# A change to a kernel

A Trainium2 kernel in raw Bass. Each change is traced through the code before it is run; then its result is given, and at the end why.

## The inputs

From the reference program:

~~~python
kernel_name = 'mk_sandwich_d1_jaxref_r8_30a805'
_drawn_inputs = setup_inputs
def setup_inputs(seed: int=0):
    np.random.seed(seed)
    _w = jnp.asarray
    def _L0_attn_setup():
        import jax, jax.numpy as jnp
        import numpy as np
        import math
        D_MODEL = 256
        N_HEADS = 16
        D_HEAD = D_MODEL // N_HEADS
        key = jax.random.key(seed)
        ks = jax.random.split(key, 6)
        B, S, D = (4, 256, D_MODEL)
        scale = 1.0 / math.sqrt(D)
        x = jax.random.normal(ks[0], (B, S, D), dtype=jnp.float32)
        Wq = jax.random.normal(ks[1], (D, D), dtype=jnp.float32) * scale
        Wk = jax.random.normal(ks[2], (D, D), dtype=jnp.float32) * scale
        Wv = jax.random.normal(ks[3], (D, D), dtype=jnp.float32) * scale
        Wo = jax.random.normal(ks[4], (D, D), dtype=jnp.float32) * scale
        bo = jax.random.normal(ks[5], (D,), dtype=jnp.float32) * 0.01
        return {'x': x, 'Wq': Wq, 'Wk': Wk, 'Wv': Wv, 'Wo': Wo, 'bo': bo}
    _L0_attn_in = _L0_attn_setup()
    def _L0_ffn_setup():
        import jax, jax.numpy as jnp
        import numpy as np
        B, S, D, H = (4, 256, 256, 1024)
        def fwht(x):
            orig_shape = x.shape
            n = orig_shape[-1]
            x = x.reshape(-1, n)
            h = 1
            while h < n:
                xb = x.reshape(-1, n // (2 * h), 2, h)
                a = xb[:, :, 0, :]
                b = xb[:, :, 1, :]
                x = jnp.stack([a + b, a - b], axis=2).reshape(-1, n)
                h *= 2
            scale = jnp.asarray(1.0 / np.sqrt(n), dtype=x.dtype)
            return (x * scale).reshape(orig_shape)
        key = jax.random.key(seed)
        kx, k1, k2, k3 = jax.random.split(key, 4)
        x = jax.random.normal(kx, (B, S, D), dtype=jnp.float32)
        W1 = jax.random.normal(k1, (H, D), dtype=jnp.float32) * (1.0 / np.sqrt(D))
        W2 = jax.random.normal(k2, (D, H), dtype=jnp.float32) * (1.0 / np.sqrt(H))
        W3 = jax.random.normal(k3, (H, D), dtype=jnp.float32) * (1.0 / np.sqrt(D))
        return {'x': x, 'W1': W1, 'W2': W2, 'W3': W3}
    _L0_ffn_in = _L0_ffn_setup()
    _d = {'L0_attn_x': _L0_attn_in['x'], 'L0_attn_Wq': _L0_attn_in['Wq'], 'L0_attn_Wk': _L0_attn_in['Wk'], 'L0_attn_Wv': _L0_attn_in['Wv'], 'L0_attn_Wo': _L0_attn_in['Wo'], 'L0_attn_bo': _L0_attn_in['bo'], 'L0_ffn_W1': _L0_ffn_in['W1'], 'L0_ffn_W2': _L0_ffn_in['W2'], 'L0_ffn_W3': _L0_ffn_in['W3']}
    _x0 = _d['L0_attn_x']
    _d['L0_attn_x'] = jax.random.normal(jax.random.fold_in(jax.random.key(seed), 1), (4, 1024, 256), dtype=_x0.dtype)
    del _x0
    return _d
def setup_inputs(seed=0):
    import zlib
    import numpy as np
    out = dict(_drawn_inputs(seed))
    spreads = {}
    factors = {}
    for name, (base, spread) in spreads.items():
        noise = np.random.default_rng([zlib.crc32(name.encode()), seed]).standard_normal(out[name].shape)
        drawn = base * np.exp(spread * noise) if base else spread * noise
        out[name] = jnp.asarray(drawn.astype(out[name].dtype))
    for name, factor in factors.items():
        out[name] = (out[name] * factor).astype(out[name].dtype)
    return out
~~~

## The kernel

This version passes the check below. Parts that the changes do not touch are left out, as marked.

~~~python
from contextlib import ExitStack
import concourse.bass as bass
from concourse import mybir
F32 = mybir.dt.float32
F32R = mybir.dt.float32r
BF16 = mybir.dt.bfloat16
ALU = mybir.AluOpType
ACT = mybir.ActivationFunctionType
AX = mybir.AxisListType
P = 128
B, S, D, H = 4, 1024, 256, 1024
HEADS, DH = 16, 16
HG = 4
KC = D // P
QT = 256
NQ = B * S // QT
NT = B * HEADS // HG
NF = H // P
EPS = 1e-5
SCALE = 0.25
# ... lines 21 to 38 left out
        self.halves = halves
        self.read = {halves.get(u, at): u for at, u in uses.items()}
        self.hi = {u[1]: 2 * at[0] + at[1] + 2 for at, u in uses.items() if u[0] == "ffn"}
# ... lines 42 to 61 left out
TAIL = Plan(
    {(0, 0): ("attn", 0), (0, 1): ("ffn", 0), (1, 0): ("ffn", 1), (1, 1): ("ffn", 2), (2, 0): ("ffn", 3), (2, 1): ("ffn", 4),
     (3, 0): ("ffn", 5), (3, 1): ("ffn", 6), (4, 0): ("ffn", 7), (4, 1): ("ln2T", 0), (5, 0): ("down", 0), (5, 1): ("down", 1)},
    {},
    {"reciprocals": (1, 1), "normalise_o": (4, 1), "oc_hi": (5, 0), "oc_lo": (5, 1),
# ... lines 67 to 75 stand in the diff
    return EARLY if not wo_stage else FULL if front else LATE
def uses_of(second, maxima, front, wo_stage, ffn_stage):
    has = {("maxT", 1): second, ("maxT", 0): maxima, "lnT": front, "qk": front, "v": front, "attn": wo_stage, "ln2T": wo_stage,
           "ffn": ffn_stage, "down": ffn_stage}
    uses = plan_of(second, maxima, front, wo_stage or ffn_stage).uses
    return {u: at for at, u in uses.items() if has.get(u, has.get(u[0]))}
def tile_of(kind, j, t):
    return {"lnT": t + 5, "qk": t + 5, "v": t + 5, "maxT": t + 1 - j, "attn": t - 4, "ln2T": t - 4, "ffn": t - 5, "down": t - 5}[kind]
# ... lines 84 to 89 stand in the diff
    return q0, CH * (c + 1) - q0
def piece(k):
# ... lines 92 to 94 left out
    return p, i, r, k0, w, k0 + w == P * (i + 1)
def each_body(body):
# ... lines 97 to 109 stand in the diff
                    order.extend(((kind, j, tile_of(kind, j, t)), 1) for (kind, j), at in uses.items() if at == (s, spot))
    each_body(body)
    banks, former, last = {}, {}, {b: (-1, None) for b in range(RING)}
    for n, (use, count) in enumerate(order):
# ... lines 114 to 120 left out
def block(nc, x, wqT, wkT, wvT, woT, bo, w1T, w3T, w2T, had, ident, upper, out):
    ctx = ExitStack()
    with ctx:
        def sb(name, shape, dt=F32):
            return ctx.enter_context(nc.sbuf_tensor(name, shape, dt))
        def sem(name):
            return ctx.enter_context(nc.semaphore(name))
        qk_dram = nc.dram_tensor("qk_scratch", [B, 4, P, 3, S], F32).ap()
        o_dram = nc.dram_tensor("o_scratch", [B, 2, HEADS, 32, CH], F32).ap()
        r_dram = nc.dram_tensor("r_scratch", [NQ, HEADS, QT], F32).ap()
        identF = sb("identF", [P, P])
# ... lines 132 to 136 left out
        wqk = [sb(f"wqk_{n}", [P, KC, 2 * D], F32R) for n in ("hi", "lo")]
        wv = [sb(f"wv_{n}", [P, KC, D], F32R) for n in ("hi", "lo")]
        wo = [sb(f"wo_{n}", [P, KC, D], F32R) for n in ("hi", "lo")]
        bo_r = [sb(f"bo_{n}", [P, D], F32R) for n in ("hi", "lo")]
        ones = sb("ones", [P, P], F32R)
        w13 = [sb(f"w13_{n}", [P, 2, KC, H], F32R) for n in ("hi", "lo")]
        w2 = [sb(f"w2_{n}", [P, NF, D], F32R) for n in ("hi", "lo")]
        xa = sb("xa", [P, 2, D])
        xn = sb("xn", [P, 2, D])
        xT = [sb(f"xT_{n}", [P, KC, QT], F32R) for n in ("hi", "lo")]
        qk = [sb(f"qk_{n}", [P, 4, QT], F32R) for n in ("hi", "lo")]
        v_all = sb("v_all", [P, 2 * S // P, D])
        Qs = [sb(f"Qs{i}", [P, 2, S], F32R) for i in range(2)]
        Ks = [sb(f"Ks{i}", [P, 2, S], F32R) for i in range(2)]
        Vg = [sb(f"Vg{i}", [P, S // P, HG, 32]) for i in range(2)]
# ... lines 152 to 160 left out
        oT = [sb(f"oT_{n}", [P, KC, QT], F32R) for n in ("hi", "lo")]
# ... lines 162 to 165 left out
        nT = [sb(f"nT_{n}", [P, KC, QT], F32R) for n in ("hi", "lo")]
        hh = [sb(f"hh_{n}", [P, NF, QT], F32R) for n in ("hi", "lo")]
# ... lines 168 to 173 left out
        flat = work[:].rearrange("p a q -> p (a q)")
        raw_q, raw_k, raw_v = (raw[:, i * 512:(i + 1) * 512].rearrange("p (k n) -> p k n", k=KC) for i in range(3))
        hadF, upF, bo_row = On[:, 0, 0:P], On[:, 0, P:2 * P], On[0:1, 1, 0:D]
        raw_wo = raw[:, 1536:2048].rearrange("p (k n) -> p k n", k=KC)
        raw_w2 = raw[:, 2048:4096].rearrange("p (c n) -> p c n", c=NF)
        had_a = flat[:, 0:2048].rearrange("p (c n) -> p c n", c=NF)
# ... lines 180 to 185 stand in the diff
        Rp = ctx.enter_context(nc.psum_tensor("Rp", [P, RING, 512], F32))
        def bank(*use):
            return Rp[:, BANKS[use][0], :]
        def bank2(*use):
            return bank(*use).rearrange("p (j d) -> p j d", j=2)
        def pair(*use):
# ... lines 192 to 201 stand in the diff
        lo_set = sem("lo_set")
        had_done = sem("had_done")
        had_out = sem("had_out")
        fly = sem("fly")
        w2_hi = sem("w2_hi")
# ... lines 207 to 218 stand in the diff
        vg_set = sem("vg_set")
        m_full, m_red = sem("m_full"), sem("m_red")
        m_all, m_hi, m_cat, m_T, m_row = (sem(n) for n in ("m_all", "m_hi", "m_cat", "m_T", "m_row"))
        mrow_in = [sem(f"mrow_in{c}") for c in range(2)]
        s_full, exp_done = sem("s_full"), sem("exp_done")
        p_masked = sem("p_masked")
        pv_done = sem("pv_done")
        o_copy = sem("o_copy")
        o_out = [sem(f"o_out{c}") for c in range(2)]
        dn_in, rd_out, rb_in, xc_in, oc_in = (sem(n) for n in ("dn_in", "rd_out", "rb_in", "xc_in", "oc_in"))
        c_dr, c_on, c_ohi, c_olo, c_attn, c_raw, c_an, c_x1, c_xn2 = (
            sem(n) for n in ("c_dr", "c_on", "c_ohi", "c_olo", "c_attn", "c_raw", "c_an", "c_x1", "c_xn2"))
# ... lines 231 to 237 left out
        def after(s, n):
            return n + LEAD if any(s is l for l in led) else n
        x_rows = x.rearrange("b (q j p) d -> (b q) p j d", j=2, p=P)
# ... lines 241 to 243 left out
        def _(sp):
            def load_xa(a):
                sp.wait_ge(a_xn, after(a_xn, a))
                sp.dma_start(xa[:], x_rows[a % NQ]).then_inc(xa_in, 16)
            def store_qk(a):
                sp.wait_ge(a_qkhi, after(a_qkhi, 2 * a + 2))
                sp.wait_ge(a_qklo, after(a_qklo, 2 * a + 2))
                cols = bass.ds((a % 4) * QT, QT)
# ... lines 252 to 265 stand in the diff
                    for half in range(2):
                        rows = bass.ds((g % 2) * 64 + (2 * p + half) * DH, DH)
                        sp.dma_start(dst[par][64 * half:64 * half + 48, p, n * CH:(n + 1) * CH].bitcast(F32),
                                     qk_dram[(t // 4) % B, kind + g // 2, rows, :, n * CH:(n + 1) * CH]
                                     .rearrange("r s q -> (r s) q"))\
                            .then_inc(stacked[par][part][p], 16)
# ... lines 272 to 287 left out
            def load_o(c):
# ... lines 289 to 292 left out
                for k in range(KC):
                    sp.dma_start(oc[:, k, :], o_dram[c // 4, q // 2, 8 * k:8 * k + 8, 0:DH,
                                                     bass.ds((q % 2) * QT, QT)]).then_inc(oc_in, 16)
            def spread_reciprocals(c):
# ... lines 297 to 300 left out
                for k in range(KC):
                    sp.dma_start(rb[:, k, :], r_dram[c, 8 * k:8 * k + 8].rearrange("h (o t) -> h o t", o=1)
                                 .to_broadcast([8, DH, QT])).then_inc(rb_in, 16)
            def store_y(c):
# ... lines 305 to 320 stand in the diff
                    fetch(t - 3)
                if ffn_stage and not second and t > 16:
# ... lines 323 to 329 stand in the diff
                if maxima:
                    maxima_rows(t + 1, (par + 1) % 2, 0)
                if second and maxima:
                    stack(t + 2, par, "K0")
                if second and t >= 3:
# ... lines 335 to 371 stand in the diff
            for n in range(2):
# ... lines 373 to 379 stand in the diff
                sp.wait_ge(o, after(o, 16 * NT))
        @blk.tensor
        def _(pe):
            def split_products(dst, left, right, lcols, rcols, k_chunks, stop=True):
                n = 0
                for lh, rh in ((0, 0), (0, 1), (1, 0)):
                    for k in range(k_chunks):
                        mm = nc.tensor.matmul(dst, left[lh][:, k, lcols], right[rh][:, k, rcols],
                                              start=(n == 0), stop=stop and n == 3 * k_chunks - 1)
                        n += 1
                return mm
# ... lines 391 to 395 left out
            def wait_for_banks(*use):
                for before in FORMER[use]:
                    s, n = read(*before)
                    pe.wait_ge(s, after(s, n))
            def x_part(kind, j, i, n):
                if i == 0:
                    wait_for_banks(kind, j, n)
                half = bank(kind, j, n)[:, i * QT:(i + 1) * QT]
                a = c = f = n
                if kind == "lnT":
# ... lines 406 to 425 stand in the diff
                        return
                    pe.wait_ge(m_cat, 2 * n + j + 1)
                    nc.tensor.matmul(half[0:32, 0:P], mcat[:, j].rearrange("p h n i -> p (h n i)").bitcast(F32),
                                     identF[:], start=True, stop=True).then_inc(m_T, 1)
                    return
                elif kind == "attn":
# ... lines 432 to 435 left out
                    for n in range(2):
                        mm = nc.tensor.matmul(half, ones[:], bo_r[n][:], start=False, stop=(n == 1))
# ... lines 438 to 481 left out
            def scores(t, par, s, p):
                c, kb = STEPS[s]
                q0, n = span(s)
                if kb == 0 and p == 0:
                    pe.wait_ge(mrow_in[c], after(mrow_in[c], 64 * (t + 1)))
                wait_for_banks("score", 2 * s + p, t)
                for half in range(2):
                    lo = 64 * half
                    mm = nc.tensor.matmul(pair("score", 2 * s + p, t)[:, half, 0:n], Ks[par][lo:lo + 50, p, kb * P:(kb + 1) * P],
                                          Qs[par][lo:lo + 50, p, q0:q0 + n], start=True, stop=True)
                mm.then_inc(s_full, 1)
            def pv(t, par, s):
                c, kb = STEPS[s]
                _, n = span(s)
                if s == 0:
                    pe.wait_ge(vg_set, after(vg_set, t + 1))
                if kb == 0:
                    pe.wait_ge(o_copy, after(o_copy, 2 * t + c))
                if diagonal(s):
                    pe.wait_ge(p_masked, 8 * t + kb + 1)
                else:
                    pe.wait_ge(exp_done, after(exp_done, 2 * NS * t + 2 * s + 2))
                for h in range(HG):
# ... lines 505 to 510 stand in the diff
                    for (kind, j), at in uses.items():
# ... lines 512 to 520 stand in the diff
                            mask_piece(t + 1, 2 * s + place)
# ... lines 522 to 548 stand in the diff
                    pe.wait_ge(lo_set, 5)
                    pe.wait_ge(w13_set, 4)
                body(t, *rest)
            each_body(bodies)
        @blk.scalar
        def _(act):
            def copy(dst, src, **kw):
                return nc.scalar.activation(dst, src, ACT.Copy, **kw)
            def x_reader(kind, j, n, reused=True):
                whole, halves = bank(kind, j, n), bank2(kind, j, n)
# ... lines 559 to 572 stand in the diff
                        act.wait_ge(vg_set, after(vg_set, a - 4))
                    copy(v_all[:, bass.ds(2 * (a % 8), 2), :], halves).then_inc(a_vout, 1)
                elif kind == "maxT":
                    act.wait_ge(m_T, after(m_T, 2 * u + j + 1))
                    act.wait_ge(mrow_in[j], after(mrow_in[j], 64 * u))
                    copy(mrow[:, j, :], whole[0:32, 0:P]).then_inc(m_row, 1)
                elif kind == "attn":
                    act.wait_ge(c_attn, after(c_attn, c + 1))
                    act.wait_ge(c_x1, after(c_x1, c))
                    copy(an, halves).then_inc(c_raw, 1)
# ... lines 583 to 600 left out
            def normalise(n, tile, count, s_nmr, done):
                act.wait_ge(s_nmr, count + 1)
                for i in range(2):
                    last = nc.scalar.activation(tile[:, i, :], tile[:, i, :], ACT.Identity, bias=nmr[:, n, i:i + 1],
                                                scale=rs[:, n, i:i + 1])
                last.then_inc(done, 1)
            def exps(t, s, p):
                _, n = span(s)
                act.wait_ge(s_full, after(s_full, 2 * NS * t + 2 * s + p + 1))
                if p == 0:
                    act.wait_ge(pv_done, after(pv_done, NS * t + s - 1))
                nc.scalar.activation(Pt[:, s % 2, 2 * p:2 * p + 2, 0:n], pair("score", 2 * s + p, t)[:, :, 0:n], ACT.Exp,
                                     scale=SCALE).then_inc(exp_done, 1)
            def copy_o(t, c):
# ... lines 615 to 632 stand in the diff
                        if wo_stage and second and (s, place) == plan.places["oc_hi"]:
                            act.wait_ge(c_on, after(c_on, c + 1))
                            copy(oT[0][:], oc).then_inc(c_ohi, 1)
# ... lines 636 to 639 left out
                        if second and s == 5 and place == 0:
                            copy_o(t, 0)
                        for spot in (0,) if place == 0 else (1, 2):
# ... lines 643 to 654 stand in the diff
                    normalise(3, yr, t - 5, f_nmr, f_yn)
            act.wait_ge(proj_in, 48)
# ... lines 657 to 673 stand in the diff
            def minus_hi(dst, src, hi):
                return nc.vector.tensor_tensor(dst, src, hi.bitcast(F32), ALU.subtract)
            def stats(n, src, k, s_st, s_mv, s_ve):
# ... lines 677 to 685 left out
                nc.vector.tensor_scalar(ve[:, n, :], mv[:, n, :, 1], EPS, None, ALU.add).then_inc(s_ve, 1)
            def apply_ln(n, dst, src, done):
                for i in range(2):
                    last = nc.vector.tensor_scalar(dst[:, i, :], src[:, i, :], mv[:, n, i, 0:1], rs[:, n, i:i + 1],
                                                   ALU.subtract, ALU.mult)
                last.then_inc(done, 1)
            def front_stats(a, early=False):
                if not early:
                    dve.wait_ge(xa_in, 16 * (a - 4))
# ... lines 695 to 702 stand in the diff
                  .then_inc(done, 1)
            def stats_y(f):
# ... lines 705 to 713 left out
            def oc_lo(c):
                dve.wait_ge(c_ohi, c + 1)
                minus_hi(oT[1][:], oc, oT[0][:]).then_inc(c_olo, 1)
            def x_reader(kind, j, n):
                whole, halves = bank(kind, j, n), bank2(kind, j, n)
# ... lines 719 to 730 stand in the diff
                        .then_inc(c_lo, 1)
                elif kind == "ffn":
# ... lines 733 to 802 left out
                    shift(3, f_rs, f + 1, f_nmr)
            nc.vector.memset(mhalf[:], -0.5)
# ... lines 805 to 835 stand in the diff
            def rstd(n, s_ve, s_rs, k):
                pool.wait_ge(s_ve, k + 1)
                nc.gpsimd.tensor_tensor(rs[:, n, :], ve[:, n, :], mhalf[:], ALU.pow).then_inc(s_rs, 1)
            def place_v(t, par, quarters):
# ... lines 840 to 842 left out
                src = v_all[:, bass.ds(8 * ((t // 4) % 2), 8), bass.ds(64 * (t % 4), 64)]\
                    .rearrange("p k (h d) -> p k h d", h=HG)
                nc.gpsimd.tensor_copy(Vg[par][:, :, :, 0:DH], src).then_inc(vg_set, 1)
            def mask(t, s):
                pool.wait_ge(exp_done, after(exp_done, 2 * NS * t + 2 * s + 2))
                nc.gpsimd.tensor_tensor(spare_p[0:1, s + 1:s + 2], spare_p[0:1, 0:1], spare_p[0:1, 0:1],
                                        ALU.add)
                v = Pt[:, s % 2, :, 0:P]
                nc.gpsimd.affine_select(out=v, in_=v, compare_op=ALU.is_ge, fill=0.0, base=0,
                                        pattern=[[0, HG], [1, P]], channel_multiplier=-1).then_inc(p_masked, 1)
            def add_y(f):
                pool.wait_ge(f_yn, f + 1)
                pool.wait_ge(y_out, after(y_out, 16 * f))
                nc.gpsimd.tensor_tensor(yo, yr, x1[f % 2], ALU.add).then_inc(f_y, 1)
            def hidden_lo(f, j):
                pool.wait_ge(f_hi, 8 * f + j + 1)
                if j == 0:
# ... lines 860 to 865 stand in the diff
                for s in range(NS):
                    if front and s == 1 and not (t == -1):
                        rstd(0, a_ve, a_rs, t + 5)
                    if wo_stage and s == plan.places["x1"]:
# ... lines 870 to 872 left out
                        nc.gpsimd.tensor_tensor(x1[c % 2], an, xc, ALU.add).then_inc(c_x1, 1)
                    if ffn_stage:
                        for j in plan.lo_before.get(s, ()):
# ... lines 876 to 883 stand in the diff
                        rstd(3, f_ve, f_rs, y)
# ... lines 885 to 898 stand in the diff
                        add_y(y)
                if t == 20:
# ... lines 901 to 920 stand in the diff
    import concourse.bacc as bacc
    from concourse.bass_utils import run_bass_kernel_spmd
    n = np.arange(P)
    had = np.ones((1, 1), np.float32)
    while had.shape[0] < P:
        had = np.block([[had, had], [had, -had]])
# ... lines 927 to 936 left out
    for name, a in arrays.items():
        a = np.ascontiguousarray(a)
        feeds[f"in_{name}"] = a
        args.append(nc.dram_tensor(f"in_{name}", a.shape, mybir.dt.from_np(a.dtype), kind="ExternalInput").ap())
# ... lines 941 to 944 left out
~~~

## The check

Each version is built for the chip and then run in the instruction-level simulator with its race detector on. The run must end, and the outputs must be finite and agree with the reference within bounds. A version can fail by a data race, a semaphore race, a deadlock, NaN or inf, wrong values, a read of memory that it has not written, or a refusal by the build. The simulator fills memory that was never written with NaN and refuses most reads of bytes that still belong to an earlier tile.

## Change 1, to the kernel above

~~~diff
--- before.py
+++ after.py
@@ -67,9 +67,11 @@
      "stats_an": (0, 1), "rstd_an": 1, "shift_an": (1, 0), "an": (1, 1), "x1": 3, "stats_x1": (2, 1), "rstd_x1": 3, "xn2": (3, 0),
      "stats_y": (0, 0), "rstd_y": 0, "shift_y": (0, 1), "norm_y": (1, 0), "y": 1},
     {2: (0,), 3: (1, 2), 4: (3, 4), 5: (5, 6), 6: (7,)}, {})
+W13_AT = [(1, 4), (1, 7), (2, 5), (3, 4)]
 LAST = {"normalise_o": (10, 1), "oc_hi": (11, 0), "oc_lo": (11, 1)}
 NONE = {"normalise_o": None, "oc_hi": None, "oc_lo": None}
-FRONT_USES = [("lnT", 0), ("v", 0), ("qk", 0), ("qk", 1)]
+FRONT = [("lnT", 0, 0), ("lnT", 0, 1)] + [use for a in range(4) for use in
+                                          ([("qk", 0, a), ("qk", 1, a), ("v", 0, a)] + [("lnT", 0, a + 2)] * (a < 2))]
 def plan_of(second, maxima, front, wo_stage):
     if not (second or maxima):
         return TAIL
@@ -84,6 +86,14 @@
 def diagonal(s):
     c, kb = STEPS[s]
     return kb >= 4 * c
+def scored(t, s):
+    if t == -1:
+        return (0, s - 8) if s >= 8 else None
+    return (t, s) if t < NT and (t or s >= 4) else None
+def valued(t, s):
+    if t == -1:
+        return (0, s - 9) if s >= 9 else None
+    return (t, s - 1) if t < NT and s and (t or s > 4) else None
 def span(s):
     c, kb = STEPS[s]
     q0 = max(CH * c, P * kb)
@@ -97,13 +107,16 @@
     for t in range(-1, 21):
         body(t, t % 2, 0 <= t < NT, t < NT - 1, t <= 10, 4 <= t <= 19, t >= 5)
 def ring_of_banks():
-    order = [((kind, j, a), 1) for a in range(4) for kind, j in FRONT_USES] + [(("had", n, 0), 2) for n in range(2)]
+    order = [(use, 1) for use in FRONT]
     def body(t, par, second, maxima, front, wo_stage, ffn_stage):
         uses = uses_of(second, maxima, front, wo_stage, ffn_stage)
         for s in range(NS):
+            if (t, s) == (-1, 4):
+                order.extend((("had", n, 0), 2) for n in range(2))
             for place in range(2):
-                if second:
-                    order.append((("score", 2 * s + place, t), 2))
+                u = scored(t, s)
+                if u:
+                    order.append((("score", 2 * u[1] + place, u[0]), 2))
                 if maxima:
                     order.append((("max", 2 * s + place, t + 1), 2))
                 for spot in (0,) if place == 0 else (1, 2):
@@ -180,6 +193,14 @@
         had_b = flat[:, 2048:4096].rearrange("p (c n) -> p c n", c=NF)
         x_early = flat[:, 1536:4096].rearrange("p (q j d) -> p q j d", q=5, j=2)
         raw_w13 = flat.rearrange("p (m k n) -> p m k n", m=2, k=KC)
+        def front_xn(a):
+            return x_early[:, a] if a < 4 else xn
+        def front_xT(a):
+            return nT if a in (1, 3) else xT
+        def front_qk(a, j):
+            if a < 4:
+                return [hh[h][:, 2 * a:2 * a + 2, :] if j else qk[h][:, 2 * (a % 2):2 * (a % 2) + 2, :] for h in range(2)]
+            return [qk[h][:, 2 * j:2 * j + 2, :] for h in range(2)]
         def w13_part(half, t):
             return w13[half][:].rearrange("p m k n -> p (m k n)")[:, bass.ds(1024 * t, 1024)]
         Vp = ctx.enter_context(nc.psum_tensor("Vp", [P, 512], F32))
@@ -192,10 +213,11 @@
             b, c = BANKS[use]
             return Rp[:, b:c + 1, :]
         consts_in = sem("consts_in")
+        rest_in = sem("rest_in")
         proj_in = sem("proj_in")
         w2_in = sem("w2_in")
         w13_in = sem("w13_in")
-        small_set = sem("small_set")
+        small_set, ones_set = sem("small_set"), sem("ones_set")
         spare_set = sem("spare_set")
         bf_set = sem("bf_set")
         hi_set = sem("hi_set")
@@ -207,12 +229,13 @@
         w2_set = sem("w2_set")
         w13_hi = sem("w13_hi")
         w13_set = sem("w13_set")
-        x_first, x_rest = sem("x_first"), sem("x_rest")
+        x_in = [sem(f"x_in{a}") for a in range(5)]
         xa_in = sem("xa_in")
         a_st, a_mv, a_ve, a_rs, a_xn = (sem(n) for n in ("a_st", "a_mv", "a_ve", "a_rs", "a_xn"))
         a_T, a_hi, a_lo = sem("a_T"), sem("a_hi"), sem("a_lo")
         a_qk, a_qkhi, a_qklo = sem("a_qk"), sem("a_qkhi"), sem("a_qklo")
-        qk_out = sem("qk_out")
+        qk_first = [sem(f"qk_first{a}") for a in range(4)]
+        qk_rest, qk_out = sem("qk_rest"), sem("qk_out")
         a_v, a_vout = sem("a_v"), sem("a_vout")
         stacked = [{part: [sem(f"stacked{n}_{part}{p}") for p in range(2)] for part in ("Q0", "K0", "Q1", "K1")}
                    for n in range(2)]
@@ -252,14 +275,26 @@
                 for half, m0_, m1_, slot in ((0, 0, 4, 0), (1, 0, 2, 1), (0, 0, 2, 2), (0, 2, 4, 1), (1, 2, 4, 2)):
                     sp.dma_start(qk_dram[a // 4, m0_:m1_, :, slot, cols].rearrange("m p t -> p m t"),
                                  qk[half][:, m0_:m1_, :].bitcast(F32)).then_inc(qk_out, 16)
+            def store_front(a, j):
+                sp.wait_ge(a_qkhi, after(a_qkhi, 2 * a + j + 1))
+                sp.wait_ge(a_qklo, after(a_qklo, 2 * a + j + 1))
+                cols = bass.ds(a * QT, QT)
+                hi, lo = (half[:].bitcast(F32) for half in front_qk(a, j))
+                for part, m, slot in ((hi, slice(j, 4, 2), 0), (lo[:, 0], j, 1), (hi[:, 0], j, 2), (hi[:, 1], j + 2, 1),
+                                      (lo[:, 1], j + 2, 2)):
+                    rows = qk_dram[0, m, :, slot, cols]
+                    sp.dma_start(rows.rearrange("m p t -> p m t") if slot == 0 else rows, part)\
+                        .then_inc(qk_rest if j else qk_first[a], 16)
             def stack(t, par, part, stored=None):
                 if t < 2:
-                    sp.wait_ge(small_set, 1)
+                    sp.wait_ge(ones_set, t + 1)
                 else:
+                    if t < 4:
+                        sp.wait_ge(qk_rest, 80 * 4)
                     scored = {"Q0": 8, "K0": 16, "Q1": 2 * NS, "K1": 2 * NS}[part]
                     sp.wait_ge(s_full, after(s_full, 2 * NS * (t - 2) + scored))
-                if stored is not None:
-                    sp.wait_ge(qk_out, after(qk_out, 80 * stored))
+                if stored is not None and stored > 4:
+                    sp.wait_ge(qk_out, after(qk_out, 80 * (stored - 4)))
                 g, n = t % 4, int(part[1])
                 dst, kind = (Qs, 0) if part[0] == "Q" else (Ks, 2)
                 for p in range(2):
@@ -305,16 +340,15 @@
                 sp.wait_ge(f_y, after(f_y, c + 1))
                 sp.dma_start(out_rows[c], yo).then_inc(y_out, 16)
             def body(t, par, second, maxima, front, wo_stage, ffn_stage):
-                if t == -1:
-                    sp.wait_ge(qk_out, after(qk_out, 80 * 4))
-                    for part in ("Q0", "K0", "Q1", "K1"):
-                        stack(0, 0, part)
                 def fetch(c):
                     load_denominators(c)
                     load_o(c)
                     spread_reciprocals(c)
                 if second:
                     maxima_rows(t, par, 1)
+                if t == 0:
+                    store_front(2, 1)
+                    store_front(3, 1)
                 if front:
                     load_xa(t + 6)
                 if wo_stage and not second and t < 19:
@@ -323,7 +357,7 @@
                     store_y(t - 6)
                 if second and maxima:
                     stack(t + 2, par, "Q0", t + 4 if front else NQ)
-                if front:
+                if front and t >= 0:
                     store_qk(t + 5)
                 if second:
                     store_o(t, 0)
@@ -335,37 +369,52 @@
                     if t == 3:
                         sp.wait_ge(w13_set, 1)
                     fetch(t - 3)
-                if maxima and not second:
-                    for part in ("Q0", "K0"):
-                        stack(t + 2, par, part, 4)
-                if maxima:
+                if t == -1:
+                    for part in ("Q0", "K0", "K1", "Q1"):
+                        stack(1, 1, part)
+                    store_qk(4)
+                    store_front(0, 1)
+                    store_front(1, 1)
+                if maxima and second:
                     stack(t + 2, par, "K1", t + 6 if front else NQ)
                     stack(t + 2, par, "Q1")
+                if t == 0:
+                    sp.wait_ge(w2_set, 1)
+                    for m, src in enumerate((w1T, w3T)):
+                        sp.dma_start(raw_w13[:, m], src.rearrange("(k p) n -> p k n", p=P)).then_inc(w13_in, 16)
                 if second:
                     store_o(t, 1)
                 if ffn_stage and second:
                     store_y(t - 5)
             for s in led:
                 sp.sem_inc(s, LEAD)
-            sp.dma_start(x_early[:, 0], x_rows[0]).then_inc(x_first, 16)
-            for dst, src in ((raw_q, wqT), (raw_k, wkT), (raw_v, wvT)):
+            def load_early(a):
+                sp.dma_start(x_early[:, a], x_rows[a]).then_inc(x_in[a], 16)
+            load_early(0)
+            sp.dma_start(identF[:], ident).then_inc(consts_in, 16)
+            for dst, src in ((raw_q, wqT), (raw_k, wkT)):
                 sp.dma_start(dst, src.rearrange("(k p) n -> p k n", p=P)).then_inc(proj_in, 16)
-            for dst, src in ((identF[:], ident), (hadF, had), (upF, upper),
-                             (raw_wo, woT.rearrange("(k p) n -> p k n", p=P)),
+            load_early(1)
+            sp.dma_start(raw_v, wvT.rearrange("(k p) n -> p k n", p=P)).then_inc(proj_in, 16)
+            for a in range(2, 5):
+                load_early(a)
+            for dst, src in ((hadF, had), (upF, upper), (raw_wo, woT.rearrange("(k p) n -> p k n", p=P)),
                              (bo_row, bo.rearrange("(o n) -> o n", o=1))):
-                sp.dma_start(dst, src).then_inc(consts_in, 16)
-            for a in range(1, 5):
-                sp.dma_start(x_early[:, a], x_rows[a]).then_inc(x_rest, 16)
+                sp.dma_start(dst, src).then_inc(rest_in, 16)
+            store_front(0, 0)
+            store_front(1, 0)
+            for a in range(2):
+                sp.wait_ge(qk_first[a], 80)
+            stack(0, 0, "Q0")
+            stack(0, 0, "K0")
+            store_front(2, 0)
+            store_front(3, 0)
             sp.dma_start(raw_w2, w2T.rearrange("(c p) n -> p c n", p=P)).then_inc(w2_in, 16)
-            for a in range(0, 4):
-                store_qk(a)
-            def bodies(t, *rest):
-                body(t, *rest)
-                if t == -1:
-                    sp.wait_ge(w2_set, 1)
-                    for m, src in enumerate((w1T, w3T)):
-                        sp.dma_start(raw_w13[:, m], src.rearrange("(k p) n -> p k n", p=P)).then_inc(w13_in, 16)
-            each_body(bodies)
+            for a in range(2, 4):
+                sp.wait_ge(qk_first[a], 80)
+            stack(0, 0, "K1")
+            stack(0, 0, "Q1")
+            each_body(body)
             store_y(NQ - 1)
             sp.wait_ge(y_out, after(y_out, 16 * NQ))
             sp.wait_ge(xa_in, 16 * (NQ - 4))
@@ -373,7 +422,7 @@
                 for part in ("Q0", "K0", "Q1", "K1"):
                     for p in range(2):
                         sp.wait_ge(stacked[n][part][p], 32 * (NT // 2 + 1 - n))
-            sp.wait_ge(qk_out, after(qk_out, 80 * NQ))
+            sp.wait_ge(qk_out, after(qk_out, 80 * (NQ - 4)))
             sp.wait_ge(rd_out, 16 * NQ)
             sp.wait_ge(dn_in, 16 * NQ)
             for o in o_out:
@@ -406,20 +455,20 @@
                     if i == 0:
                         pe.wait_ge(a_xn, after(a_xn, a + 1))
                     for k in range(2):
-                        mm = nc.tensor.transpose(half[:, k * P:(k + 1) * P], xn[:, k, i * P:(i + 1) * P], identF[:])
+                        mm = nc.tensor.transpose(half[:, k * P:(k + 1) * P], front_xn(a)[:, k, i * P:(i + 1) * P], identF[:])
                     done = a_T
                 elif kind == "qk":
                     if i == 0:
                         pe.wait_ge(a_hi, a + 1)
                         pe.wait_ge(a_lo, a + 1)
-                    m = 2 * j + i
-                    mm = split_products(half, wqk, xT, slice(m * P, (m + 1) * P), slice(0, QT), KC)
+                    m = 2 * i + j if a < 4 else 2 * j + i
+                    mm = split_products(half, wqk, front_xT(a), slice(m * P, (m + 1) * P), slice(0, QT), KC)
                     done = a_qk
                 elif kind == "v":
                     if i == 0:
                         pe.wait_ge(a_hi, a + 1)
                         pe.wait_ge(a_lo, a + 1)
-                    mm = split_products(half, xT, wv, slice(i * P, (i + 1) * P), slice(0, D), KC)
+                    mm = split_products(half, front_xT(a), wv, slice(i * P, (i + 1) * P), slice(0, D), KC)
                     done = a_v
                 elif kind == "maxT":
                     if i == 1:
@@ -505,6 +554,15 @@
                     mm = nc.tensor.matmul(Vp[32 * h:32 * h + 32, CH - n:CH], Vg[par][:, kb, h, :],
                                           Pt[:, s % 2, h, 0:n], start=(kb == 0), stop=(kb == 4 * c + 3))
                 mm.then_inc(pv_done, 1)
+            def hadamard():
+                pe.wait_ge(w2_in, 16)
+                for c in range(NF):
+                    if c % 4 == 0:
+                        wait_for_banks("had", c // 4, 0)
+                    mm = nc.tensor.matmul(pair("had", c // 4, 0)[:, c // 2 % 2, (c % 2) * D:(c % 2 + 1) * D], hadF, raw_w2[:, c, :],
+                                          start=True, stop=True)
+                    if c % 4 == 3:
+                        mm.then_inc(had_done, 1)
             def body(t, par, second, maxima, front, wo_stage, ffn_stage):
                 uses, plan = uses_of(second, maxima, front, wo_stage, ffn_stage), plan_of(second, maxima, front, wo_stage)
                 def use_half(s, place, i):
@@ -512,9 +570,12 @@
                         if (s, place) == (plan.halves.get((kind, j), at) if i else at):
                             x_part(kind, j, i, tile_of(kind, j, t))
                 for s in range(NS):
+                    if (t, s) == (-1, 4):
+                        hadamard()
                     for place in range(2):
-                        if second:
-                            scores(t, par, s, place)
+                        u = scored(t, s)
+                        if u:
+                            scores(u[0], u[0] % 2, u[1], place)
                         if maxima:
                             max_piece(t + 1, (par + 1) % 2, 2 * s + place)
                         if maxima:
@@ -522,27 +583,22 @@
                         for spot in (0,) if place == 0 else (1, 2):
                             use_half(s, spot, 0)
                             use_half(s, spot, 1)
-                        if second and s and place == 1:
-                            pv(t, par, s - 1)
+                        u = valued(t, s)
+                        if u and place == 1:
+                            pv(u[0], u[0] % 2, u[1])
+                        if (t, s, place) == (0, 0, 1):
+                            pv(0, 0, 3)
                 if second:
                     pv(t, par, NS - 1)
-            pe.wait_ge(consts_in, 16 * 5)
-            pe.wait_ge(hi_set, 4)
-            pe.wait_ge(lo_set, 4)
+            pe.wait_ge(consts_in, 16)
             pe.wait_ge(small_set, 1)
-            for a in range(0, 4):
-                for u in FRONT_USES:
-                    for i in range(2):
-                        x_part(*u, i, a)
+            for kind, j, a in FRONT:
+                if (kind, j, a) == ("qk", 0, 0):
+                    pe.wait_ge(hi_set, 3)
+                    pe.wait_ge(lo_set, 3)
+                for i in range(2):
+                    x_part(kind, j, i, a)
             pe.wait_ge(bf_set, 2)
-            pe.wait_ge(w2_in, 16)
-            for c in range(NF):
-                if c % 4 == 0:
-                    wait_for_banks("had", c // 4, 0)
-                mm = nc.tensor.matmul(pair("had", c // 4, 0)[:, c // 2 % 2, (c % 2) * D:(c % 2 + 1) * D], hadF, raw_w2[:, c, :],
-                                      start=True, stop=True)
-                if c % 4 == 3:
-                    mm.then_inc(had_done, 1)
             def bodies(t, *rest):
                 if t == 4:
                     pe.wait_ge(w2_set, 1)
@@ -559,14 +615,19 @@
                 a = u = c = f = n
                 if kind == "lnT":
                     act.wait_ge(a_T, after(a_T, a + 1))
-                    act.wait_ge(a_v, after(a_v, a))
-                    act.wait_ge(a_qk, after(a_qk, 2 * a))
-                    copy(xT[0][:].rearrange("p k t -> p (k t)"), whole).then_inc(a_hi, 1)
+                    if a >= 2:
+                        act.wait_ge(a_v, after(a_v, a if a > 4 else a - 1))
+                        act.wait_ge(a_qk, after(a_qk, 2 * (a if a > 4 else a - 1)))
+                    copy(front_xT(a)[0][:].rearrange("p k t -> p (k t)"), whole).then_inc(a_hi, 1)
                 elif kind == "qk":
                     act.wait_ge(a_qk, after(a_qk, 2 * a + j + 1))
-                    if j == 0:
-                        act.wait_ge(qk_out, after(qk_out, 80 * a))
-                    copy(qk[0][:, 2 * j:2 * j + 2, :], halves).then_inc(a_qkhi, 1)
+                    if j == 0 and 2 <= a <= 4:
+                        act.wait_ge(qk_first[a - 2], 80)
+                    if j == 1 and a == 4:
+                        act.wait_ge(qk_first[3], 80)
+                    if j == 0 and a > 4:
+                        act.wait_ge(qk_out, after(qk_out, 80 * (a - 4)))
+                    copy(front_qk(a, j)[0], halves).then_inc(a_qkhi, 1)
                 elif kind == "v":
                     act.wait_ge(a_v, after(a_v, a + 1))
                     if reused:
@@ -615,18 +676,26 @@
                 act.wait_ge(pv_done, after(pv_done, NS * t + 4 + 8 * c))
                 act.wait_ge(o_out[c], after(o_out[c], 16 * t))
                 copy(On[:, c, :], Vp[:, :]).then_inc(o_copy, 1)
+            def hadamard_out():
+                for n in range(2):
+                    act.wait_ge(had_done, n + 1)
+                    copy(flat[:, n * 1024:(n + 1) * 1024].rearrange("p (b n) -> p b n", b=2), pair("had", n, 0),
+                         scale=1.0 / 64).then_inc(had_out, 1)
             def body(t, par, second, maxima, front, wo_stage, ffn_stage):
                 uses, plan = uses_of(second, maxima, front, wo_stage, ffn_stage), plan_of(second, maxima, front, wo_stage)
                 c = t - 4
                 tail = TAIL.places if t > 15 else LAST if t == 15 else NONE
                 for s in range(NS):
+                    if (t, s) == (-1, 4):
+                        hadamard_out()
                     for place in range(2):
                         if ffn_stage:
                             for j, at in plan.hi.items():
                                 if 2 * s + place == at:
                                     hidden_hi(t - 5, j)
-                        if second:
-                            exps(t, s, place)
+                        u = scored(t, s)
+                        if u:
+                            exps(u[0], u[1], place)
                         if wo_stage and t < 19 and (s, place) == tail["oc_hi"]:
                             act.wait_ge(c_on, after(c_on, c + 2))
                             copy(oT[0][:], oc).then_inc(c_ohi, 1)
@@ -643,12 +712,13 @@
                             u = plan.read.get((s, spot))
                             if u in uses:
                                 x_reader(*u, tile_of(*u, t))
-                    if t == -1 and s == 8:
+                    if t == 0 and s == 9:
                         act.wait_ge(fly, 12)
                         copy(w2[0][:], had_b).then_inc(w2_hi, 1)
-                    if second and front and not wo_stage and s == 8:
+                    if (t, s) in W13_AT:
+                        n = W13_AT.index((t, s))
                         act.wait_ge(w13_in, 32)
-                        copy(w13_part(0, t), flat[:, bass.ds(1024 * t, 1024)]).then_inc(w13_hi, 1)
+                        copy(w13_part(0, n), flat[:, bass.ds(1024 * n, 1024)]).then_inc(w13_hi, 1)
                 if second:
                     copy_o(t, 1)
                 if ffn_stage and second or t == 20:
@@ -657,17 +727,12 @@
             copy(wqk[0][:, :, 0:D], raw_q).then_inc(hi_set, 1)
             copy(wqk[0][:, :, D:2 * D], raw_k).then_inc(hi_set, 1)
             copy(wv[0][:], raw_v).then_inc(hi_set, 1)
-            act.wait_ge(consts_in, 16 * 5)
+            for use in FRONT:
+                x_reader(*use, reused=False)
+            act.wait_ge(rest_in, 64)
             act.wait_ge(small_set, 1)
             copy(bo_r[0][0:1, :], bo_row).then_inc(hi_set, 1)
             copy(wo[0][:], raw_wo).then_inc(hi_set, 1)
-            for a in range(0, 4):
-                for u in FRONT_USES:
-                    x_reader(*u, a, reused=False)
-            for n in range(2):
-                act.wait_ge(had_done, n + 1)
-                copy(flat[:, n * 1024:(n + 1) * 1024].rearrange("p (b n) -> p b n", b=2), pair("had", n, 0),
-                     scale=1.0 / 64).then_inc(had_out, 1)
             each_body(body)
         @blk.vector
         def _(dve):
@@ -695,8 +760,9 @@
                 stats(0, x_early[:, a] if early else xa, a, a_st, a_mv, a_ve)
             def front_ln(a, early=False):
                 dve.wait_ge(a_rs, a + 1)
-                dve.wait_ge(a_T, after(a_T, a))
-                apply_ln(0, xn, x_early[:, a] if early else xa, a_xn)
+                if not early:
+                    dve.wait_ge(a_T, after(a_T, a))
+                apply_ln(0, front_xn(a), x_early[:, a] if early else xa, a_xn)
             def shift(n, s_rs, k, done):
                 dve.wait_ge(s_rs, k)
                 nc.vector.scalar_tensor_tensor(nmr[:, n, :], mv[:, n, :, 0], -1.0, rs[:, n, :], ALU.mult, ALU.mult)\
@@ -719,12 +785,12 @@
                 a = c = f = n
                 if kind == "lnT":
                     dve.wait_ge(a_hi, a + 1)
-                    minus_hi(xT[1][:].rearrange("p k t -> p (k t)"), whole, xT[0][:].rearrange("p k t -> p (k t)"))\
-                        .then_inc(a_lo, 1)
+                    hi, lo = (half[:].rearrange("p k t -> p (k t)") for half in front_xT(a))
+                    minus_hi(lo, whole, hi).then_inc(a_lo, 1)
                 elif kind == "qk":
                     dve.wait_ge(a_qkhi, after(a_qkhi, 2 * a + j + 1))
-                    minus_hi(qk[1][:, 2 * j:2 * j + 2, :], halves, qk[0][:, 2 * j:2 * j + 2, :])\
-                        .then_inc(a_qklo, 1)
+                    hi, lo = front_qk(a, j)
+                    minus_hi(lo, halves, hi).then_inc(a_qklo, 1)
                 elif kind == "ln2T":
                     dve.wait_ge(c_hi, c + 1)
                     minus_hi(nT[1][:].rearrange("p k t -> p (k t)"), whole, nT[0][:].rearrange("p k t -> p (k t)"))\
@@ -805,31 +871,32 @@
             nc.vector.memset(ones[:].bitcast(F32), 1.0)
             for n in range(2):
                 nc.vector.memset(bo_r[n][:].bitcast(F32), 0.0)
-            for i in range(2):
-                nc.vector.memset(Ks[i][32:64, :, :].bitcast(F32), 1.0)
-                nc.vector.memset(Ks[i][96:128, :, :].bitcast(F32), 1.0)
-                nc.vector.memset(Vg[i][:, :, :, DH:32], 1.0)
             nc.vector.memset(spare[:], 0.0).then_inc(small_set, 1)
-            dve.wait_ge(x_first, 16)
-            front_stats(0, early=True)
-            front_ln(0, early=True)
-            dve.wait_ge(proj_in, 48)
-            for n, (dst, src, hi) in enumerate(((wqk[1][:, :, 0:D], raw_q, wqk[0][:, :, 0:D]),
-                                                (wqk[1][:, :, D:2 * D], raw_k, wqk[0][:, :, D:2 * D]),
-                                                (wv[1][:], raw_v, wv[0][:]),
-                                                (bo_r[1][0:1, :], bo_row, bo_r[0][0:1, :]),
-                                                (wo[1][:], raw_wo, wo[0][:]))):
+            def split(n):
+                dst, src, hi = ((wqk[1][:, :, 0:D], raw_q, wqk[0][:, :, 0:D]), (wqk[1][:, :, D:2 * D], raw_k, wqk[0][:, :, D:2 * D]),
+                                (wv[1][:], raw_v, wv[0][:]), (bo_r[1][0:1, :], bo_row, bo_r[0][0:1, :]),
+                                (wo[1][:], raw_wo, wo[0][:]))[n]
                 dve.wait_ge(hi_set, n + 1)
                 minus_hi(dst, src, hi).then_inc(lo_set, 1)
+            def early_ln(a):
+                dve.wait_ge(x_in[a], 16)
+                front_stats(a, early=True)
+                front_ln(a, early=True)
+            early_ln(0)
+            split(0)
+            early_ln(1)
+            split(1)
+            split(2)
+            for kind, j, a in FRONT:
+                x_reader(kind, j, a)
+                if (kind, j, a) == ("lnT", 0, 1):
+                    early_ln(2)
+                if kind == "qk" and j == 1 and a < 2:
+                    early_ln(a + 3)
+            split(3)
+            split(4)
             nc.vector.tensor_copy(identB[:], identF[:]).then_inc(bf_set, 1)
             nc.vector.tensor_scalar(maskB[:], upF, NEG, None, ALU.mult).then_inc(bf_set, 1)
-            dve.wait_ge(x_rest, 64)
-            for a in range(0, 4):
-                x_reader("lnT", 0, a)
-                front_stats(a + 1, early=True)
-                x_reader("qk", 0, a)
-                front_ln(a + 1, early=True)
-                x_reader("qk", 1, a)
             each_body(body)
         @blk.gpsimd
         def _(pool):
@@ -860,6 +927,18 @@
                     pool.wait_ge(f_down, after(f_down, 2 * f))
                 nc.gpsimd.tensor_tensor(hh[1][:, j, :], hf[:, j % 2, :], hh[0][:, j, :].bitcast(F32), ALU.subtract)\
                   .then_inc(f_lo, 1)
+            def butterflies(n):
+                if n == 0:
+                    pool.wait_ge(had_out, 2)
+                    pool.wait_ge(a_xn, after(a_xn, 5))
+                else:
+                    pool.wait_ge(fly, 4 * n)
+                src, dst = (had_b, had_a) if n == 1 else (had_a, had_b)
+                for q in range(4):
+                    c = (q >> n << (n + 1)) + q % 2 ** n
+                    o = c + 2 ** n
+                    nc.gpsimd.tensor_tensor(dst[:, c, :], src[:, c, :], src[:, o, :], ALU.add)
+                    nc.gpsimd.tensor_tensor(dst[:, o, :], src[:, c, :], src[:, o, :], ALU.subtract).then_inc(fly, 1)
             def body(t, par, second, maxima, front, wo_stage, ffn_stage):
                 plan = plan_of(second, maxima, front, wo_stage)
                 c, f, y = t - 4, t - 5, t - 5 if second else t - 6
@@ -876,8 +955,9 @@
                             hidden_lo(f, j)
                     if wo_stage and s == plan.places["rstd_an"]:
                         rstd(1, c_ve, c_rs, 2 * c)
-                    if second and diagonal(s):
-                        mask(t, s)
+                    u = scored(t, s)
+                    if u and diagonal(u[1]):
+                        mask(*u)
                     if wo_stage and s == plan.places["rstd_x1"]:
                         rstd(2, c_ve, c_rs, 2 * c + 1)
                     if (ffn_stage and second or t >= 17) and s == plan.places["rstd_y"]:
@@ -885,14 +965,17 @@
                     if ffn_stage:
                         for j in plan.lo_after.get(s, ()):
                             hidden_lo(f, j)
-                    if t == -1 and s == 9:
+                    if t == 0 and s in (4, 5, 6):
+                        butterflies(s - 4)
+                    if t == 0 and s == 11:
                         pool.wait_ge(w2_hi, 1)
                         nc.gpsimd.tensor_tensor(w2[1][:], had_b, w2[0][:].bitcast(F32), ALU.subtract)\
                           .then_inc(w2_set, 1)
-                    if second and front and not wo_stage and s == 9:
-                        pool.wait_ge(w13_hi, t + 1)
-                        nc.gpsimd.tensor_tensor(w13_part(1, t), flat[:, bass.ds(1024 * t, 1024)],
-                                                w13_part(0, t).bitcast(F32), ALU.subtract).then_inc(w13_set, 1)
+                    if (t, s - 1) in W13_AT:
+                        n = W13_AT.index((t, s - 1))
+                        pool.wait_ge(w13_hi, n + 1)
+                        nc.gpsimd.tensor_tensor(w13_part(1, n), flat[:, bass.ds(1024 * n, 1024)],
+                                                w13_part(0, n).bitcast(F32), ALU.subtract).then_inc(w13_set, 1)
                     if maxima and s == 4:
                         place_v(t + 1, (par + 1) % 2, 4 if t == -1 else t + 5 if front else NQ)
                     if (ffn_stage and second or t >= 17) and s == plan.places["y"]:
@@ -901,20 +984,18 @@
                     rstd(3, f_ve, f_rs, f)
                     add_y(f)
             nc.gpsimd.memset(spare_p[:], 0.0).then_inc(spare_set, 1)
+            pool.wait_ge(small_set, 1)
+            rstd(0, a_ve, a_rs, 0)
+            for i in range(2):
+                nc.gpsimd.memset(Ks[i][:].bitcast(F32), 1.0).then_inc(ones_set, 1)
+                if i == 0:
+                    rstd(0, a_ve, a_rs, 1)
+            rstd(0, a_ve, a_rs, 2)
+            for i in range(2):
+                nc.gpsimd.memset(Vg[i][:, :, :, DH:32], 1.0).then_inc(ones_set, 1)
+            for a in range(3, 5):
+                rstd(0, a_ve, a_rs, a)
             pool.wait_ge(spare_set, 1)
-            pool.wait_ge(small_set, 1)
-            for a in range(0, 5):
-                rstd(0, a_ve, a_rs, a)
-            pool.wait_ge(had_out, 2)
-            pool.wait_ge(a_xn, after(a_xn, 5))
-            for n, (src, dst) in enumerate(((had_a, had_b), (had_b, had_a), (had_a, had_b))):
-                if n:
-                    pool.wait_ge(fly, 4 * n)
-                for q in range(4):
-                    c = (q >> n << (n + 1)) + q % 2 ** n
-                    o = c + 2 ** n
-                    nc.gpsimd.tensor_tensor(dst[:, c, :], src[:, c, :], src[:, o, :], ALU.add)
-                    nc.gpsimd.tensor_tensor(dst[:, o, :], src[:, c, :], src[:, o, :], ALU.subtract).then_inc(fly, 1)
             each_body(body)
 def kernel(**inputs):
     import numpy as np
~~~

### Trace

1. Hunks in order.
- `W13_AT`, `FRONT`: new placement of the w13 splits and a new startup order for tiles a=0..3.
- `scored`, `valued`: steps 0..3 of attention tile 0 move into t=-1, s=8..11.
- `ring_of_banks`: bank order follows `FRONT`, with `had` at (-1,4).
- `front_xn`, `front_xT`, `front_qk`: x_early in place, nT for a=1,3, hh for j=1.
- Semaphores: `rest_in`, `ones_set`, `x_in[5]`, `qk_first[4]`, `qk_rest`.
- SP: `store_front`, new waits in `stack`, new load order, w13 load at t=0.
- PE: reordered front, `hadamard()` at (-1,4), early scores and pv.
- ACT: WAR waits, `hadamard_out`, w2 at (0,9), w13 by `W13_AT`.
- DVE: `split`, `early_ln`; memsets of Ks and Vg leave.
- Pool: those memsets, `butterflies` at t=0, early masks.

2. Semaphore room. About ten semaphores are added to a set of roughly a hundred, against the 256 on the core, of which some are reserved. No tensor is added.

3. x_early. Part a sits at flat 1536+512a. `apply_ln(0, front_xn(a), x_early[:, a] ...)` is in place for a<4, and a=4 writes xn. Can dropping `a_T` for early tiles harm xn? Only a=4 writes it, and a=5 waits a_T≥5, after lnT 4. `hadamard_out` writes flat 0:2048 over part 0: it waits had_done, which PE raises after every front transpose. `butterflies(0)` writes 2048:4096 over parts 1..4: had_out≥2 covers the transposes and `a_xn` 5 covers DVE's read of part 4. Closed.

4. mv, ve and rs at index 0. DVE order is stats(a), ln(a), stats(a+1); ln(a) waits a_rs≥a+1, so Pool has read ve first. Pool's rstd(a+1) waits a_ve≥a+2, which DVE reaches only after ln(a). mhalf is covered by small_set.

5. xT and nT. a=2 reuses a=0's xT and waits a_v≥1, a_qk≥2. a=3 reuses nT after a_v≥2, a_qk≥4. a=4 needs a=2 finished: a_v≥3, a_qk≥6. a=5 needs a=4: a_v≥5, a_qk≥10. Each count names the tile that last used the buffer. DVE's lo writes follow a_hi.

6. qk and hh. `m = 2 * i + j` puts m=j and m=j+2 in the two halves. `store_front` writes hi of both to slot 0, Q lo and Q hi to slots 1 and 2, K hi and K lo to slots 1 and 2: the same layout as `store_qk`. Reuse: a=2 waits qk_first[0]≥80, a=3 waits qk_first[1], a=4 j=0 overwrites a=2's chunks after qk_first[2], and j=1 overwrites a=3's after qk_first[3]. Each semaphore gets 5×16=80. hh holds j=1 until ffn at t=5; SP waits qk_rest≥320 before tile 2's stack, whose data reaches scores and then ACT. Sound.

7. Stacks. Tiles 0 and 1 have g//2=0, so they read only m=0,2, from j=0. Q0/K0 of tile 0 need columns 0:512, that is a=0,1; K1/Q1 wait for a=2,3. Tile 2 reads m=1,3: 20 DMAs ×16=320 matches. All four j=1 stores are issued before that wait: a=0,1 at t=-1, a=2,3 at the start of t=0.

8. Could qk_out be met by mixed increments? Store 4 is its first. ACT's a=5 write waits 80, a=6 waits 160, so a later store cannot be issued before the earlier ones land. At t=0, K1 has stored=6 and waits 160; stores 4 and 5 are already issued. At t=2, Q0 also waits 160, with store 6 gated by ACT. The last wait is 80·12=960. The counts agree.

9. Ones rows. Pool memsets all of Ks[0], Ks[1]; ones_set is 1, then 2. `stack` waits t+1 before its DMA. Vg's ones columns are set by Pool before `place_v`, whose vg_set PE waits for; each core keeps its own partitions and takes its share in order. mrow DMAs still write Qs, untouched by the memset.

10. Startup constants. `consts_in` 16 covers identF. hadF and upF come under rest_in; PE reaches hadF through rest_in → hi_set 4 → `split(3)` → bf_set 2. raw_q, raw_k, raw_v reach DVE through hi_set, after ACT's proj_in 48. Startup cycle: early_ln(1) needs rstd 1, which follows the first Ks memset, with no wait between them. early_ln(2) needs rstd 2, after Ks[1]. early_ln(3) precedes lnT 3 on PE. No cycle. DVE now calls `x_reader` for v; the tail of that function is left out.

11. Attention of tile 0, NS=12. t=-1: s=8..11 gives scores 0..3, and pv 0..2 come at s=9..11. (0,0,1) gives pv 3. At t=0, scores 4..11, then pv 4 at s=5, and pv 11 at the end. Every step occurs once. exps(0,2) waits pv_done≥1, issued at (-1,9). exps(0,4) waits 3, from (-1,11). copy_o(0,0) at (0,5) waits 4, from (0,0,1); pv 4 then waits o_copy 1. Masks 0..3 come at t=-1 and raise p_masked to 4, as pv 3 needs. The bank order list uses the same `scored`, and `had` precedes s=4 in both.

12. Does `scores(0,...)` at (-1,8) wait for something later on PE? It needs mrow_in[0]≥64, from maxT 0 of tile 0 in the same body. EARLY's places are left out. SP reaches `maxima_rows(0, 0, 0)` after only load_xa(5), which needs a_xn 5, so SP does not block it. The position of maxT 0 relative to s=8, on PE, ACT and DVE, stays open; no printed line shows a cycle.

13. Pt overwritten early: if raw shares those bytes (its definition is left out), PE has passed bf_set and `hadamard` before the first early score, hence before ACT's exps. The left-out alias brings no race under that reading.

14. Stack of tile 2 over Qs[0]: Q0 waits s_full 8, now met at (-1,11). Chunk-0 maxima reads precede mrow_in[0], hence those scores. K0 waits 16 and K1/Q1 wait 24, both inside t=0, after all maxima pieces of tile 0.

15. w2 and w13. Butterflies at (0,4..6) bring fly to 12; ACT copies at (0,9), Pool subtracts at (0,11) and sets w2_set. SP waits there at the end of t=0. Does anything before (0,11) need what SP then holds back? maxima_rows for tile 0 chunk 1, the stacks, store_qk(5) and store_o(0,0) are all issued earlier; only the w13 loads, store_o(0,1) and body 1 follow. No deadlock. The w13 load overwrites had_a/had_b after both readers. Parts split at (1,5), (1,8), (2,6), (3,5), before PE's w13_set≥4 at t=4; fetch at t=3 still waits 1.

16. The local `scored` in `stack` only shadows the function there, where the function is not called.

17. Weighing: the riskiest new access is the early scores of tile 0 and their wait on mrow_in. Pt reuse is closed by `pv_done`, and Vp reuse by `o_copy`. The reuse of hh is closed by `sp.wait_ge(qk_rest, 80 * 4)`. A deadlock over the unseen EARLY places is the remaining risk. The forecast is that the version passes.

Verdict before the run: it passes the check (chance of passing: 82 in 100).

### Result

The version passed the check.

## Why change 1 passed

A near version failed with a data race:

~~~text
RaceCondition: Serialization hazard (Pool instruction with Q7 core 2 writing SBUF partitions 32-47 then Pool instruction with Q7 core 0 writing SBUF partitions 32-47): the earlier instruction is Pool instruction #7 and engine Pool is only synchronized with Pool instructions through #4 when the current instruction issues; two Q7 cores both reading, or both writing, the same 16 SBUF partitions at the same time can corrupt data and hang the Pool engine (seen on trn2 hardware). Make the Pool engine wait for the earlier instruction's completion before it issues the current one.
Earlier instruction:
[cut]
~~~

From that version to this one (the hunks that bear on the fault; 4 others are left out):

~~~diff
--- before.py
+++ after.py
@@ -284,8 +285,8 @@
                     rows = qk_dram[0, m, :, slot, cols]
                     sp.dma_start(rows.rearrange("m p t -> p m t") if slot == 0 else rows, part)\
-                        .then_inc(qk_rest if j else qk_first, 16)
+                        .then_inc(qk_rest if j else qk_first[a], 16)
             def stack(t, par, part, stored=None):
                 if t < 2:
-                    sp.wait_ge(ones_set, 2 * t + 2)
+                    sp.wait_ge(ones_set, t + 1)
                 else:
                     if t < 4:
@@ -983,6 +988,5 @@
             rstd(0, a_ve, a_rs, 0)
             for i in range(2):
-                for rows in (slice(32, 64), slice(96, 128)):
-                    nc.gpsimd.memset(Ks[i][rows, :, :].bitcast(F32), 1.0).then_inc(ones_set, 1)
+                nc.gpsimd.memset(Ks[i][:].bitcast(F32), 1.0).then_inc(ones_set, 1)
                 if i == 0:
                     rstd(0, a_ve, a_rs, 1)
~~~

The weakest place is the ones fill of `Ks`, now on Pool, where each fill is issued right after an `rstd` with no wait between the two. The line that keeps it right is `nc.gpsimd.memset(Ks[i][:].bitcast(F32), 1.0)`: it starts at partition 0, as the full-height `rs` write in `rstd` does. Core k then writes the same 16 partitions in each, and its own order is enough.

The near version filled `slice(32, 64)` and `slice(96, 128)`. Cores are counted from the operand's start partition, so core 0 writes 32-47 in the first of these, while core 2 writes 32-47 in a full-height instruction. The message names exactly this overlap. It does not print the pair; likely it is an `rstd` followed by a `Ks` fill. The deciding rule comes from the message and the settled core mapping. The Trainium skill's GPSIMD engine reference adds that consecutive Pool instructions are no barrier between cores.

The wider fill also writes the rows that the stack DMAs supply. `sp.wait_ge(ones_set, t + 1)` orders those DMAs after it: 1 for `Ks[0]`, 2 for `Ks[1]`, matching one increment per fill.

On a chip. No chip run of this version is shown, and a pass in the simulator leaves that open.

The trace in hindsight. The forecast was right. Step 9 came nearest to the Pool question: "Pool memsets all of Ks[0], Ks[1]" gives `ones_set` 1, then 2, and "each core keeps its own partitions" is the needed reason, but it is said there of the `Vg` fill and `place_v`. The trace did not apply it to the `Ks` fills or compare start partitions with the neighbouring `rstd` calls, and step 17 ranked the early scores as the riskiest access instead. 

Step 12 left the EARLY placement of maxT open; the pass settles that the simulator meets no deadlock there. Step 13 rested on the left-out definition of `raw`; the pass shows no reported race, but does not confirm the assumed alias. Step 10 left the tail of DVE's `x_reader` unseen.

To carry over. When a fill of a partition slice moves to Pool, compare its start partition with those of the unwaited Pool instructions around it: differing starts can put two Q7 cores on the same 16 partitions. If the fill is widened to start at 0, check that the DMAs into the added rows wait for it.
